# A change to a kernel

A Trainium2 kernel in raw Bass. Each change is traced through the code before it is run; then its result is given, and at the end why.

## The kernel

This version passes the check below. Parts that the changes do not touch are left out, as marked.

~~~python
from contextlib import ExitStack
import concourse.bass as bass
from concourse import mybir
F32 = mybir.dt.float32
BF16 = mybir.dt.bfloat16
U32 = mybir.dt.uint32
ALU = mybir.AluOpType
ACT = mybir.ActivationFunctionType
AX = mybir.AxisListType
P = 128
EPS = 1e-5
def build_layer(nc, xT, x, Wq, Wdown, bdown, Wup, Wout, biases, w_router, W1, b1, W2, out,
                x1_dram, score_dram, chosen_dram, proc_dram):
    N, D = out.shape
    H, DH = 16, D // 16
    L = Wdown.shape[1]
    F = W1.shape[1]
    S = 1024
    B = N // S
    TB = S // P
    K = S // 2
    SB_ = K // P
    KD = D // P
    FT = F // P
    PAIRS = H * H * DH
    ZROW = B * K
    TILES = B * TB
    QH_POOL = 9
    PG_POOL = 9
    SCALE = float(DH) ** -0.5
    with ExitStack() as ctx:
        def sb(name, shape, dt=F32):
            return ctx.enter_context(nc.sbuf_tensor(name, shape, dt))
        def ps(name):
            return ctx.enter_context(nc.psum_tensor(name, [P, 512], F32))
        def sem(name):
            return ctx.enter_context(nc.semaphore(name))
# ... lines 38 to 53 left out
        after = sb("after", [P, P])
# ... lines 55 to 82 left out
        rank_f = sb("rank_f", [P, TB])
        rank_u = sb("rank_u", [P, TB], U32)
        chosen = sb("chosen", [P, TB])
        route_f = sb("route_f", [P, TB])
        route = [sb(f"route{i}", [P, TB], U32) for i in range(3)]
        gate_exp = sb("gate_exp", [P, TB])
        gate = [sb(f"gate{i}", [P, TB]) for i in range(3)]
        slot_base = sb("slot_base", [P, 1])
        x1_batch = sb("x1_batch", [P, TB, D])
        chosen_x = sb("chosen_x", [P, SB_, D])
# ... lines 93 to 104 left out
        psQ, psKV, psO, psW, psF0, psF1, psP, psR = [ps(n) for n in
            ("psQ", "psKV", "psO", "psW", "psF0", "psF1", "psP", "psR")]
# ... lines 107 to 111 left out
        score_stored, row_loaded, batch_loaded = sem("score_stored"), sem("row_loaded"), sem("batch_loaded")
        chosen_scattered, chosen_loaded = sem("chosen_scattered"), sem("chosen_loaded")
        zero_stored = sem("zero_stored")
        proc_stored = [sem(f"proc_stored{i}") for i in range(2)]
        x1_back_loaded = [sem(f"x1_back_loaded{i}") for i in range(2)]
        out_stored = [sem(f"out_stored{i}") for i in range(2)]
        upd_gathered = [sem(f"upd_gathered{i}") for i in range(2)]
        passed = {"DVE": sem("dve_passed"), "Pool": sem("pool_passed"), "SP": sem("sp_passed")}
# ... lines 120 to 123 left out
        qk_pool, qk_dve, logits_ready = sem("qk_pool"), sem("qk_dve"), sem("logits_ready")
        max_ready, exp_ready = sem("max_ready"), sem("exp_ready")
        inv_ready, probs_ready = sem("inv_ready"), sem("probs_ready")
        pv_pool, pv_dve, oT_made, oT_copied = sem("pv_pool"), sem("pv_dve"), sem("oT_made"), sem("oT_copied")
# ... lines 128 to 130 left out
        gated_ready, z_ready, zstats_ready = sem("gated_ready"), sem("z_ready"), sem("zstats_ready")
        zmv_ready, zvar_ready, zrstd_ready = sem("zmv_ready"), sem("zvar_ready"), sem("zrstd_ready")
        out_ready = sem("out_ready")
        score_kept, compared, ranked = sem("score_kept"), sem("compared"), sem("ranked")
        rank_added = sem("rank_added")
        rank_step, routed, shifted_route, gate_exped = sem("rank_step"), sem("routed"), sem("shifted_route"), sem("gate_exped")
        chosenT_made, chosenT_copied = sem("chosenT_made"), sem("chosenT_copied")
        hid_made, hid_ready, proc_made, proc_ready = sem("hid_made"), sem("hid_ready"), sem("proc_made"), sem("proc_ready")
        def wait(eng, s, value):
            if not (isinstance(value, int) and value <= 0):
                eng.wait_ge(s, value)
        def wait_alone(eng, s, value):
            wait(eng, s, value)
            if not isinstance(value, int):
                eng.sem_inc(passed[eng.engine.name], 1)
        N_PROJ, N_REST = 5, 6
        N_ZERO = 1 + 2 * B * K // S
        QK, SM, PV, OUT, NORM = 1, 2, 3, 4, 5
        LAST = 3 * TB
        FIRST = 4
        def has(T, lag):
            return not isinstance(T, int) or 0 <= T - lag < TILES
        def batch(b, lag):
            return not isinstance(b, int) or 0 <= b - lag < B
        def program(eng, step):
            for b in range(FIRST):
                for t in range(TB):
                    step(b, t)
            with eng.Fori(FIRST, B) as b:
                for t in range(TB):
                    step(b, t)
            for b in range(B, B + 4):
                for t in range(TB):
                    step(b, t)
        def hidden_tiles(t):
            return (2 * t - 2, 2 * t - 1) if 1 <= t <= 4 else ()
        def slot_tiles(t):
            return {5: (0,), 6: (1,), 7: (2, 3)}.get(t, ())
        block = ctx.enter_context(nc.Block())
        @block.sync
        def _(sp):
            def load_xT(T, t):
                wait_alone(sp, lat_made, T - 3)
                wait_alone(sp, q_made, T - 3)
                sp.dma_start(xT_sb[:, t % 4, :, :], xT[bass.ds(T * P, P), :].rearrange("k (a n) -> k a n", a=KD)
                             ).then_inc(xT_loaded[t % 4], 16)
            sp.dma_start(wdown_sb[:], Wdown.rearrange("(a k) n -> k a n", a=KD)).then_inc(proj_loaded, 16)
            load_xT(0, 0)
            sp.dma_start(bdown_sb[:], bdown).then_inc(proj_loaded, 16)
            sp.dma_start(wq_sb[:], Wq.rearrange("(a k) n -> k a n", a=KD)).then_inc(proj_loaded, 16)
            sp.dma_start(bias_sb[:], biases).then_inc(proj_loaded, 16)
            sp.dma_start(wup_sb[:], Wup).then_inc(proj_loaded, 16)
# ... lines 183 to 195 left out
            def step(b, t):
                T = b * TB + t
                if has(T, 0):
                    load_xT(T + 2, t + 2)
                if has(T, OUT - 1):
                    i = T - OUT + 1
                    c = (t - OUT + 1) % 4
                    wait_alone(sp, resid_ready, i - 3)
                    sp.dma_start(x_sb[:, c, :], x[bass.ds(i * P, P), :]).then_inc(x_loaded[c], 16)
                if has(T, LAST):
                    f = T - LAST
                    wait_alone(sp, z_ready, f - 1)
                    sp.dma_start(x1_back[:, t % 2, :], x1_dram[bass.ds(f * P, P), :]
                                 ).then_inc(x1_back_loaded[t % 2], 16)
                if has(T, LAST + 2):
                    f = T - LAST - 2
                    wait_alone(sp, out_ready, f + 1)
                    sp.dma_start(out[bass.ds(f * P, P), :], out_sb[:, t % 2, :]).then_inc(out_stored[t % 2], 16)
                if has(T, NORM):
                    i = T - NORM
                    c = (t - NORM) % 4
                    wait_alone(sp, x1_ready, i + 1)
                    sp.dma_start(x1_dram[bass.ds(i * P, P), :], x1_sb[:, c, :]).then_inc(x1_stored[c], 16)
                if batch(b, 1) and t == 4:
                    wait_alone(sp, score_kept, b)
                    sp.dma_start(score_dram.rearrange("a (t p) -> (a p) t", p=P), score_old[:],
                                 allow_slow_non_contiguous=True).then_inc(score_stored, 16)
                    wait_alone(sp, score_stored, 16 * b)
                    wait_alone(sp, compared, TB * (b - 1))
                    sp.dma_start(score_row[:], score_dram.broadcast_to([P, S])).then_inc(row_loaded, 16)
                if batch(b, 1) and t == 5:
                    for c in range(4):
                        wait_alone(sp, x1_stored[c], 16 * TB // 4 * b)
                    wait_alone(sp, chosen_scattered, 16 * TB * (b - 1))
                    sp.dma_start(x1_batch[:], x1_dram[bass.ds((b - 1) * S, S), :].rearrange("(n p) d -> p n d", p=P)
                                 ).then_inc(batch_loaded, 16)
                if batch(b, 2) and t == 0:
                    wait_alone(sp, chosen_scattered, 16 * TB * (b - 1))
                    wait_alone(sp, chosenT_made, KD * (b - 2))
                    sp.dma_start(chosen_x[:], chosen_dram.rearrange("(s p) d -> p s d", p=P)
                                 ).then_inc(chosen_loaded, 16)
                if batch(b, 2):
                    if t == 5 and isinstance(b, int) and b == 2:
                        sp.wait_ge(zero_stored, 16 * N_ZERO)
                    for s in slot_tiles(t):
                        n = (b - 2) * SB_ + s
                        wait_alone(sp, proc_ready, n + 1)
                        sp.dma_start(proc_dram[bass.ds(n * P, P), :], proc_sb[:, s % 2, :]
                                     ).then_inc(proc_stored[s % 2], 16)
                if isinstance(b, int) and b == 0 and t == 0:
                    sp.wait_ge(dve_consts, 1)
                    sp.dma_start(proc_dram[ZROW:ZROW + 1, :], zero_rows[0:1, 0:D]).then_inc(zero_stored, 16)
                    rows = S // 2
                    for n in range(B * K // rows):
                        sp.dma_start(proc_dram[n * rows:(n + 1) * rows, :].rearrange("(p a) d -> p (a d)", p=P),
                                     zero_rows[:]).then_inc(zero_stored, 16)
            program(sp, step)
            for c in range(2):
                sp.wait_ge(out_stored[c], 16 * TILES // 2)
                sp.wait_ge(proc_stored[c], 16 * B * SB_ // 2)
                sp.wait_ge(xT_loaded[c], 16 * (TILES // 4 + 1))
            for c in range(4):
                sp.wait_ge(x1_stored[c], 16 * TILES // 4)
        @block.tensor
        def _(pe):
            def bias_rows(acc, n):
                pe.matmul(acc[:, 0:D], ones_parts[:], bias_parts[:, n * D:(n + 1) * D], start=True, stop=False)
            def step(b, t):
                T = b * TB + t
# ... lines 265 to 291 left out
                if has(T, 0):
                    wait(pe, lat_copied, T + 1)
                    pe.matmul(psKV[:], latT_sb[:], wup_sb[:], start=True, stop=True).then_inc(kv_made, 1)
                if batch(b, 2) and t == 1:
                    wait(pe, chosen_loaded, 16 * (b - 1))
                    wait(pe, hid_ready, (b - 2) * FT)
                    for a in range(KD):
                        for s in range(SB_):
                            mm = pe.transpose(psF[a][:, s * P:(s + 1) * P], chosen_x[:, s, a * P:(a + 1) * P], ident[:])
                        mm.then_inc(chosenT_made, 1)
                if batch(b, 2):
                    for f in hidden_tiles(t):
                        n = (b - 2) * FT + f
                        wait(pe, hid_ready, n - 1)
                        if f < 2:
                            wait(pe, chosenT_copied, KD * (b - 1))
                        for a in range(KD):
                            mm = pe.matmul(psF[f % 2][:], w1_sb[:, a, f * P:(f + 1) * P], chosenT[:, a, :],
                                           start=(a == 0), stop=(a == KD - 1))
                        mm.then_inc(hid_made, 1)
                    for s in slot_tiles(t):
                        n = (b - 2) * SB_ + s
                        wait(pe, hid_ready, (b - 1) * FT)
                        wait(pe, proc_ready, n)
                        bias_rows(psP, 2)
                        for f in range(FT):
                            mm = pe.matmul(psP[:, 0:D], hidT[:, f, s * P:(s + 1) * P], w2_sb[:, f, :],
                                           start=False, stop=(f == FT - 1))
                        mm.then_inc(proc_made, 1)
                if has(T, PV):
                    i = T - PV
                    u = (t - PV) % 2
                    wait(pe, oT_copied, i)
                    for a in range(KD):
                        for n, g in enumerate([*range(PG_POOL, H), *range(PG_POOL)]):
                            if a == 0 and n == 0:
                                wait(pe, pv_dve, i + 1)
                            if a == 0 and g == 0:
                                wait(pe, pv_pool, i + 1)
                            mm = pe.matmul(psO[:, a * P:(a + 1) * P],
                                           pv_prod[:, u, g * D + a * P:g * D + (a + 1) * P], ident[:],
                                           start=(n == 0), stop=(n == H - 1), is_transpose=True)
                    mm.then_inc(oT_made, 1)
                if batch(b, 1) and t in (4, 5):
                    for j in range(4 * t - 16, 4 * t - 12):
                        wait(pe, compared, TB * (b - 1) + j + 1)
                        if j == 0:
                            wait(pe, ranked, b - 1)
                        for n in range(TB):
                            mm = pe.matmul(psR[:, n:n + 1], beats[:, j % 2, n * P:(n + 1) * P], ones_col[:],
                                           start=(j == 0 and n == 0), stop=False, skip_group_check=True)
                        mm = pe.matmul(psR[:, j:j + 1], ties[:, j % 2, :], ones_col[:],
                                       start=False, stop=(j == TB - 1), skip_group_check=True)
                        mm.then_inc(rank_added, 1)
            pe.wait_ge(proj_loaded, 16 * N_PROJ)
            pe.wait_ge(consts_ready, 1)
# ... lines 348 to 350 left out
        def _(act):
            def step(b, t):
                T = b * TB + t
                if has(T, 0):
                    wait(act, lat_made, T + 1)
                    wait(act, kv_made, T)
                    nc.scalar.activation(latT_sb[0:L, :], psKV[0:L, 0:P], ACT.Identity, bias=bdown_sb[:]
                                         ).then_inc(lat_copied, 1)
                    wait(act, q_made, T + 1)
                    wait(act, qk_dve, T - 1)
                    wait(act, qk_pool, T - 1)
                    nc.scalar.activation(q_sb[:, t % 2, :], psQ[:, 0:D], ACT.Copy, scale=SCALE).then_inc(q_copied, 1)
                    wait(act, kv_made, T + 1)
                    wait(act, pv_dve, T - 3)
                    wait(act, pv_pool, T - 3)
                    nc.scalar.activation(kv_sb[:, t % 4, :], psKV[:], ACT.Copy).then_inc(kv_copied, 1)
                if batch(b, 1) and t == 5:
                    wait(act, score_kept, b)
                    wait(act, routed, b - 1)
                    nc.scalar.activation(gate_exp[:], score_old[:], ACT.Exp, scale=-1.0).then_inc(gate_exped, 1)
                if has(T, SM):
                    i = T - SM
                    wait(act, max_ready, i + 1)
                    wait(act, probs_ready, i)
                    for h in range(H):
                        e = nc.scalar.activation(expo[:, h * H:(h + 1) * H], logits[:, h * H:(h + 1) * H], ACT.Exp,
                                                 bias=neg_max[:, h:h + 1], accum_out=row_sum[:, h:h + 1])
                    e.then_inc(exp_ready, 1)
                if has(T, LAST):
                    f = T - LAST
                    wait(act, upd_gathered[t % 2], 16 * ((b - 3) * (TB // 2) + t // 2 + 1))
                    wait(act, shifted_route, 2 * (b - 1))
                    wait(act, z_ready, f)
                    nc.scalar.activation(upd_gated[:], upd[:, t % 2, :], ACT.Copy, scale=gate[2][:, t:t + 1]
                                         ).then_inc(gated_ready, 1)
                if batch(b, 2):
                    if t == 1:
                        for a in range(KD):
                            wait(act, chosenT_made, KD * (b - 2) + a + 1)
                            wait(act, hid_made, (b - 2) * FT)
                            nc.scalar.activation(chosenT[:, a, :], psF[a][:], ACT.Copy).then_inc(chosenT_copied, 1)
                    for f in hidden_tiles(t):
                        wait(act, hid_made, (b - 2) * FT + f + 1)
                        wait(act, proc_made, (b - 2) * SB_)
                        nc.scalar.activation(hidT[:, f, :], psF[f % 2][:], ACT.Gelu_apprx_tanh,
                                             bias=b1_sb[:, f:f + 1]).then_inc(hid_ready, 1)
                    for s in slot_tiles(t):
                        wait(act, proc_made, (b - 2) * SB_ + s + 1)
                        wait(act, proc_stored[s % 2], 16 * ((b - 2) * (SB_ // 2) + s // 2))
                        nc.scalar.activation(proc_sb[:, s % 2, :], psP[:, 0:D], ACT.Copy).then_inc(proc_ready, 1)
                if has(T, PV):
                    i = T - PV
                    wait(act, oT_made, i + 1)
                    wait(act, attn_made, i)
                    nc.scalar.activation(oT_sb[:], psO[:, 0:D].rearrange("p (a n) -> p a n", a=KD), ACT.Copy
                                         ).then_inc(oT_copied, 1)
            act.wait_ge(proj_loaded, 16 * N_PROJ)
            program(act, step)
        def heads(ap, h0, h1):
            return ap.rearrange("p (h d) -> p h d", h=H)[:, h0:h1, :].unsqueeze(2).broadcast_to([P, h1 - h0, H, DH])
        def qk_products(eng, t, h0, h1):
            u = t % 2
            keys = kv_sb[:, t % 4, :].rearrange("p (g e) -> p g e", g=H)[:, :, 0:DH]
            return eng.tensor_tensor(
                qk_prod[:, u, h0 * H * DH:h1 * H * DH].rearrange("p (h g d) -> p h g d", h=h1 - h0, g=H),
                heads(q_sb[:, u, :], h0, h1), keys.unsqueeze(1).broadcast_to([P, h1 - h0, H, DH]), ALU.mult)
        def pv_products(eng, t, g0, g1):
            u = t % 2
            weight = probs[:, u, :].rearrange("p (h g) -> p g h", h=H)[:, g0:g1, :]
            values = kv_sb[:, t % 4, :].rearrange("p (g e) -> p g e", g=H)[:, g0:g1, DH:2 * DH]
            return eng.tensor_tensor(
                pv_prod[:, u, g0 * H * DH:g1 * H * DH].rearrange("p (g h d) -> p g h d", g=g1 - g0, h=H),
                weight.unsqueeze(3).broadcast_to([P, g1 - g0, H, DH]),
                values.unsqueeze(2).broadcast_to([P, g1 - g0, H, DH]), ALU.mult)
        @block.gpsimd
        def _(pool):
# ... lines 427 to 437 left out
            def step(b, t):
                T = b * TB + t
                if has(T, PV):
                    i = T - PV
                    wait(pool, probs_ready, i + 1)
                    wait(pool, oT_made, i - 1)
                    pv_products(pool, t - PV, 0, PG_POOL).then_inc(pv_pool, 1)
                if has(T, LAST):
                    f = T - LAST
                    if t == 0:
                        for c in range(2):
                            wait(pool, proc_stored[c], (b - 2) * (16 * SB_ // 2))
                        wait(pool, zero_stored, 16 * N_ZERO)
                        wait(pool, shifted_route, 2 * (b - 1))
                    wait_alone(pool, gated_ready, f - 1)
                    pool.indirect_dma_start(upd[:, t % 2, :], None, proc_dram,
                                            bass.IndirectOffsetOnAxis(route[2][:, t:t + 1], 0)
                                            ).then_inc(upd_gathered[t % 2], 16)
                if has(T, QK):
                    i = T - QK
                    wait(pool, q_copied, i + 1)
                    wait(pool, kv_copied, i + 1)
                    wait(pool, logits_ready, 2 * (i - 1))
                    qk_products(pool, t - QK, 0, QH_POOL).then_inc(qk_pool, 1)
                if has(T, OUT):
                    i = T - OUT
                    wait(pool, var_ready, i + 1)
                    wait(pool, x1_ready, i)
                    pool.tensor_tensor(rstd[:], var_eps[:], minus_half[:], ALU.pow).then_inc(rstd_ready, 1)
                if has(T, LAST + 1):
                    f = T - LAST - 1
                    c = (t - 1) % 2
                    wait(pool, zvar_ready, f + 1)
                    wait(pool, out_ready, f - 1)
                    pool.tensor_tensor(z_rstd[:, c:c + 1], z_var_eps[:, c:c + 1], minus_half[:], ALU.pow
                                       ).then_inc(zrstd_ready, 1)
                if batch(b, 1) and t in (6, 7):
                    if t == 6:
                        wait(pool, routed, b)
                        wait(pool, batch_loaded, 16 * b)
                        wait_alone(pool, chosen_loaded, 16 * (b - 1))
                    for n in range(4 * t - 24, 4 * t - 20):
                        pool.indirect_dma_start(chosen_dram, bass.IndirectOffsetOnAxis(rank_u[:, n:n + 1], 0),
                                                x1_batch[:, n, :], None, bounds_check=K - 1, oob_is_err=False
                                                ).then_inc(chosen_scattered, 16)
            program(pool, step)
        @block.vector
        def _(dve):
# ... lines 486 to 500 left out
            dve.wait_ge(consts_ready, 1)
            def reduce_logits(u, h0, h1):
                return dve.tensor_reduce(
                    logits[:, h0 * H:h1 * H],
                    qk_prod[:, u, h0 * H * DH:h1 * H * DH].rearrange("p (n d) -> p n d", d=DH), AX.X, ALU.add)
            def step(b, t):
                T = b * TB + t
                if t == 0 and (batch(b, 2) or batch(b, 3)):
                    wait(dve, gated_ready, (b - 3) * TB)
                    for c in range(2):
                        wait(dve, upd_gathered[c], (b - 3) * (16 * TB // 2))
                    if batch(b, 3):
                        dve.tensor_copy(route[2][:], route[1][:])
                        dve.tensor_copy(gate[2][:], gate[1][:]).then_inc(shifted_route, 1)
                    else:
                        dve.memset(route[2][:], 0)
                        dve.memset(gate[2][:], 0.0).then_inc(shifted_route, 1)
                    if batch(b, 2):
                        dve.wait_ge(shifted_route, 2 * b - 3)
                        dve.tensor_copy(route[1][:], route[0][:])
                        dve.tensor_copy(gate[1][:], gate[0][:]).then_inc(shifted_route, 1)
                    else:
                        dve.wait_ge(shifted_route, 2 * b - 3)
                        dve.memset(gate[1][:], 0.0).then_inc(shifted_route, 1)
                if t == 0 and batch(b, 2) and batch(b, 1):
                    dve.tensor_scalar(slot_base[:], slot_base[:], float(K), None, ALU.add)
                if has(T, NORM):
                    i = T - NORM
                    c = (t - NORM) % 4
# ... lines 530 to 533 left out
                    dve.tensor_scalar(x1_sb[:, c, :], resid[:], mean_var[:, 0:1], rstd[:, 0:1],
                                      ALU.subtract, ALU.mult).then_inc(x1_ready, 1)
                if has(T, LAST + 2):
                    f = T - LAST - 2
                    wait(dve, zrstd_ready, f + 1)
                    wait(dve, out_stored[t % 2], 16 * ((b - 3) * (TB // 2) + (t - 2) // 2))
                    dve.tensor_scalar(out_sb[:, t % 2, :], z_sb[:, t % 2, :], z_mean_var[:, t % 2, 0:1],
                                      z_rstd[:, t % 2:t % 2 + 1], ALU.subtract, ALU.mult).then_inc(out_ready, 1)
                if has(T, NORM):
                    wait(dve, x1_ready, i + 1)
# ... lines 544 to 550 left out
                if batch(b, 1) and t == 4:
                    wait(dve, score_ready, TB * b)
                    wait(dve, score_stored, 16 * (b - 1))
                    wait(dve, gate_exped, b - 1)
                    wait(dve, compared, TB * (b - 1))
                    dve.tensor_copy(score_old[:], score_new[:]).then_inc(score_kept, 1)
                if has(T, SM):
                    i = T - SM
                    wait(dve, exp_ready, i)
                    wait(dve, qk_dve, i + 1)
                    reduce_logits((t - SM) % 2, QH_POOL, H).then_inc(logits_ready, 1)
                    wait(dve, qk_pool, i + 1)
                    reduce_logits((t - SM) % 2, 0, QH_POOL).then_inc(logits_ready, 1)
                    wait(dve, logits_ready, 2 * (i + 1))
                    dve.tensor_reduce(neg_max[:], logits[:].rearrange("p (h g) -> p h g", h=H), AX.X, ALU.max,
                                      negate=True).then_inc(max_ready, 1)
                if has(T, OUT):
# ... lines 568 to 571 left out
                    wait(dve, x1_ready, i)
                    dve.tensor_tensor(resid[:], psW[:, 0:D], x_sb[:, c, :], ALU.add).then_inc(resid_ready, 1)
                if has(T, PV):
                    i = T - PV
                    wait(dve, probs_ready, i + 1)
                    wait(dve, oT_made, i - 1)
                    pv_products(dve, t - PV, PG_POOL, H).then_inc(pv_dve, 1)
                if has(T, OUT):
                    i = T - OUT
                    wait(dve, resid_ready, i + 1)
                    dve.bn_stats(stats[:], resid[:]).then_inc(stats_ready, 1)
                if has(T, QK):
                    i = T - QK
                    wait(dve, q_copied, i + 1)
                    wait(dve, kv_copied, i + 1)
                    wait(dve, logits_ready, 2 * (i - 1))
                    qk_products(dve, t - QK, QH_POOL, H).then_inc(qk_dve, 1)
                if has(T, OUT):
                    i = T - OUT
                    wait_alone(dve, stats_ready, i + 1)
                    dve.bn_aggr(mean_var[:], stats[:]).then_inc(mv_ready, 1)
                if has(T, LAST):
                    f = T - LAST
                    u = t % 2
                    wait(dve, gated_ready, f + 1)
                    wait(dve, x1_back_loaded[u], 16 * ((b - 3) * (TB // 2) + t // 2 + 1))
                    wait(dve, out_ready, f - 1)
                    dve.scalar_tensor_tensor(out=z_sb[:, u, :], in0=x1_back[:, u, :], scalar=2.0, in1=upd_gated[:],
                                             op0=ALU.mult, op1=ALU.add).then_inc(z_ready, 1)
                if has(T, OUT):
                    wait(dve, mv_ready, T - OUT + 1)
                    dve.tensor_scalar(var_eps[:], mean_var[:, 1:2], EPS, None, ALU.add).then_inc(var_ready, 1)
                if has(T, LAST):
                    wait(dve, z_ready, f + 1)
# ... lines 606 to 610 left out
                    wait(dve, zrstd_ready, f - 1)
                    dve.tensor_scalar(z_var_eps[:, u:u + 1], z_mean_var[:, u, 1:2], EPS, None, ALU.add
                                      ).then_inc(zvar_ready, 1)
                if batch(b, 1) and t in (4, 5):
                    if t == 4:
                        wait(dve, row_loaded, 16 * b)
                    for j in range(4 * t - 16, 4 * t - 12):
                        own = score_old[:, j:j + 1]
                        wait(dve, rank_added, TB * (b - 1) + j - 1)
                        dve.tensor_scalar(beats[:, j % 2, 0:(j + 1) * P], score_row[:, 0:(j + 1) * P], own, None,
                                          ALU.is_lt)
# ... lines 622 to 624 left out
                        dve.scalar_tensor_tensor(out=ties[:, j % 2, :], in0=score_row[:, j * P:(j + 1) * P], scalar=own,
                                                 in1=after[:], op0=ALU.is_equal, op1=ALU.mult).then_inc(compared, 1)
                if has(T, SM):
                    i = T - SM
                    wait(dve, exp_ready, i + 1)
                    dve.reciprocal(row_inv[:], row_sum[:]).then_inc(inv_ready, 1)
                    wait(dve, inv_ready, i + 1)
                    wait(dve, pv_pool, i - 1)
                    wait(dve, pv_dve, i - 1)
                    dve.tensor_tensor(probs[:, (t - SM) % 2, :].rearrange("p (h g) -> p h g", h=H),
                                      expo[:].rearrange("p (h g) -> p h g", h=H),
                                      row_inv[:].unsqueeze(2).broadcast_to([P, H, H]), ALU.mult
                                      ).then_inc(probs_ready, 1)
                if batch(b, 1) and t == 5:
                    r = 5 * (b - 1)
                    wait(dve, rank_added, TB * b)
                    wait(dve, chosen_scattered, 16 * TB * (b - 1))
                    dve.tensor_copy(rank_f[:], psR[:, 0:TB]).then_inc(ranked, 1)
                    wait(dve, ranked, b)
                    dve.tensor_copy(rank_u[:], rank_f[:])
                    dve.tensor_scalar(chosen[:], rank_f[:], float(K), None, ALU.is_lt)
                    dve.tensor_scalar(route_f[:], rank_f[:], slot_base[:], None, ALU.add).then_inc(rank_step, 1)
                    wait(dve, rank_step, r + 1)
                    dve.tensor_tensor(route_f[:], route_f[:], chosen[:], ALU.mult).then_inc(rank_step, 1)
                    wait(dve, gate_exped, b)
                    dve.tensor_scalar(gate_exp[:], gate_exp[:], 1.0, None, ALU.add).then_inc(rank_step, 1)
                    wait(dve, rank_step, r + 2)
                    dve.tensor_scalar(route[0][:], route_f[:], float(ZROW), None, ALU.add).then_inc(rank_step, 1)
                    wait(dve, rank_step, r + 3)
                    dve.reciprocal(gate[0][:], gate_exp[:]).then_inc(rank_step, 1)
                    wait(dve, rank_step, r + 5)
                    dve.tensor_copy(chosen[:], rank_f[:]).then_inc(routed, 1)
            program(dve, step)
_WEIGHTS = ["Wq", "Wdown", "bdown", "Wup", "Wout", "biases", "w_router", "W1", "b1", "W2"]
def kernel(L0_attn_x, L0_attn_Wq, L0_attn_bq, L0_attn_Wdown, L0_attn_bdown, L0_attn_Wup, L0_attn_bup, L0_attn_Wout,
           L0_attn_bout, L0_ffn_w_router, L0_ffn_W1, L0_ffn_b1, L0_ffn_W2, L0_ffn_b2):
    import numpy as np
    import concourse.bacc as bacc
    from concourse.bass_utils import run_bass_kernel_spmd
    Bn, Sn, Dn = L0_attn_x.shape
    x = np.asarray(L0_attn_x).reshape(Bn * Sn, Dn)
    xT = x.reshape(Bn * Sn // P, P, Dn // P, P).transpose(0, 3, 2, 1).reshape(Bn * Sn, Dn)
    pad = np.zeros((2 * P, Dn), x.dtype)
    arrays = {
        "xT": np.ascontiguousarray(np.concatenate([xT, pad])), "x": np.ascontiguousarray(np.concatenate([x, pad])),
        "Wq": L0_attn_Wq, "Wdown": L0_attn_Wdown,
        "biases": np.concatenate([np.asarray(v) for v in (L0_attn_bq, L0_attn_bout, L0_ffn_b2)])[None, :],
        "bdown": np.asarray(L0_attn_bdown)[:, None],
        "Wup": np.concatenate([np.asarray(L0_attn_Wup), np.asarray(L0_attn_bup)[None, :]]),
        "Wout": L0_attn_Wout, "w_router": np.asarray(L0_ffn_w_router)[None, :],
        "W1": L0_ffn_W1, "b1": np.asarray(L0_ffn_b1).reshape(-1, P).T, "W2": L0_ffn_W2,
    }
    arrays = {k: np.ascontiguousarray(v) for k, v in arrays.items()}
    nc = bacc.Bacc("TRN2", target_bir_lowering=False, num_devices=1)
    ap = {k: nc.dram_tensor(k, v.shape, mybir.dt.from_np(v.dtype), kind="ExternalInput").ap()
          for k, v in arrays.items()}
    out = nc.dram_tensor("out", (Bn * Sn, Dn), F32, kind="ExternalOutput").ap()
    x1_dram = nc.dram_tensor("x1_dram", (Bn * Sn, Dn), F32, kind="Internal").ap()
    score_dram = nc.dram_tensor("score_dram", (1, Sn), F32, kind="Internal").ap()
    chosen_dram = nc.dram_tensor("chosen_dram", (Sn // 2, Dn), F32, kind="Internal").ap()
    proc_dram = nc.dram_tensor("proc_dram", (Bn * Sn // 2 + 1, Dn), F32, kind="Internal").ap()
    build_layer(nc, ap["xT"], ap["x"], *[ap[k] for k in _WEIGHTS], out, x1_dram, score_dram, chosen_dram, proc_dram)
    r = run_bass_kernel_spmd(nc, [arrays], core_ids=[0])
    return r.results[0]["out"].reshape(Bn, Sn, Dn)
~~~

## The check

Each version is built for the chip and then run in the instruction-level simulator with its race detector on. The run must end, and the outputs must be finite and agree with the reference within bounds. A version can fail by a data race, a semaphore race, a deadlock, NaN or inf, wrong values, a read of memory that it has not written, or a refusal by the build. The simulator fills memory that was never written with NaN and refuses most reads of bytes that still belong to an earlier tile. The race detector takes semaphore waits and drains, with what follows from them, as order. Queue order serves between TensorE's matmuls and transposes, except in the row-tile case below; on another engine it does not order a compute instruction's write after an earlier compute instruction's read, whatever the distance. It also counts as data races, when nothing orders them, two engines on one PSUM bank and 32-partition quadrant, reads included; two matmuls from different row tiles of one tiling mode into one bank and quadrant; and two Pool instructions in which different Q7 cores both read or both write the same 16 partitions, the cores being counted from each operand's start partition. A wait on an engine's compute instruction covers its earlier compute instructions. Most reads of SBUF or PSUM bytes last written under another tensor's name are refused, padding included.

## Change 1, to the kernel above

~~~diff
--- before.py
+++ after.py
@@ -25,8 +25,8 @@
     PAIRS = H * H * DH
     ZROW = B * K
     TILES = B * TB
-    QH_POOL = 9
-    PG_POOL = 9
+    QH_POOL = (10, 7, 7, 8, 10, 10, 10, 10)
+    PG_POOL = (10, 8, 8, 8, 10, 11, 11, 11)
     SCALE = float(DH) ** -0.5
     with ExitStack() as ctx:
         def sb(name, shape, dt=F32):
@@ -146,8 +146,8 @@
         N_PROJ, N_REST = 5, 6
         N_ZERO = 1 + 2 * B * K // S
         QK, SM, PV, OUT, NORM = 1, 2, 3, 4, 5
-        LAST = 3 * TB
-        FIRST = 4
+        LAST = 4 * TB
+        FIRST = 5
         def has(T, lag):
             return not isinstance(T, int) or 0 <= T - lag < TILES
         def batch(b, lag):
@@ -159,13 +159,17 @@
             with eng.Fori(FIRST, B) as b:
                 for t in range(TB):
                     step(b, t)
-            for b in range(B, B + 4):
+            for b in range(B, B + 5):
                 for t in range(TB):
                     step(b, t)
         def hidden_tiles(t):
-            return (2 * t - 2, 2 * t - 1) if 1 <= t <= 4 else ()
+            return {6: (2, (0, 1)), 7: (2, (2, 3)), 0: (3, (4, 5)), 1: (3, (6, 7))}.get(t, (2, ()))
         def slot_tiles(t):
-            return {5: (0,), 6: (1,), 7: (2, 3)}.get(t, ())
+            return (t - 2,) if 2 <= t <= 5 else ()
+        def compared_tiles(t):
+            return (2 * t - 8, 2 * t - 7) if t >= 4 else ()
+        def scattered_tiles(t):
+            return {1: (0, 1, 2), 2: (3, 4, 5), 3: (6, 7)}.get(t, ())
         block = ctx.enter_context(nc.Block())
         @block.sync
         def _(sp):
@@ -223,22 +227,22 @@
                     wait_alone(sp, score_stored, 16 * b)
                     wait_alone(sp, compared, TB * (b - 1))
                     sp.dma_start(score_row[:], score_dram.broadcast_to([P, S])).then_inc(row_loaded, 16)
+                if batch(b, 2) and t == 4:
+                    wait_alone(sp, chosen_scattered, 16 * TB * (b - 1))
+                    wait_alone(sp, chosenT_made, KD * (b - 2))
+                    sp.dma_start(chosen_x[:], chosen_dram.rearrange("(s p) d -> p s d", p=P)
+                                 ).then_inc(chosen_loaded, 16)
                 if batch(b, 1) and t == 5:
                     for c in range(4):
                         wait_alone(sp, x1_stored[c], 16 * TB // 4 * b)
                     wait_alone(sp, chosen_scattered, 16 * TB * (b - 1))
                     sp.dma_start(x1_batch[:], x1_dram[bass.ds((b - 1) * S, S), :].rearrange("(n p) d -> p n d", p=P)
                                  ).then_inc(batch_loaded, 16)
-                if batch(b, 2) and t == 0:
-                    wait_alone(sp, chosen_scattered, 16 * TB * (b - 1))
-                    wait_alone(sp, chosenT_made, KD * (b - 2))
-                    sp.dma_start(chosen_x[:], chosen_dram.rearrange("(s p) d -> p s d", p=P)
-                                 ).then_inc(chosen_loaded, 16)
-                if batch(b, 2):
-                    if t == 5 and isinstance(b, int) and b == 2:
+                if batch(b, 3):
+                    if t == 2 and isinstance(b, int) and b == 3:
                         sp.wait_ge(zero_stored, 16 * N_ZERO)
                     for s in slot_tiles(t):
-                        n = (b - 2) * SB_ + s
+                        n = (b - 3) * SB_ + s
                         wait_alone(sp, proc_ready, n + 1)
                         sp.dma_start(proc_dram[bass.ds(n * P, P), :], proc_sb[:, s % 2, :]
                                      ).then_inc(proc_stored[s % 2], 16)
@@ -292,26 +296,28 @@
                 if has(T, 0):
                     wait(pe, lat_copied, T + 1)
                     pe.matmul(psKV[:], latT_sb[:], wup_sb[:], start=True, stop=True).then_inc(kv_made, 1)
-                if batch(b, 2) and t == 1:
+                if batch(b, 2) and t == 5:
                     wait(pe, chosen_loaded, 16 * (b - 1))
                     wait(pe, hid_ready, (b - 2) * FT)
                     for a in range(KD):
                         for s in range(SB_):
                             mm = pe.transpose(psF[a][:, s * P:(s + 1) * P], chosen_x[:, s, a * P:(a + 1) * P], ident[:])
                         mm.then_inc(chosenT_made, 1)
-                if batch(b, 2):
-                    for f in hidden_tiles(t):
-                        n = (b - 2) * FT + f
+                lag, hidden = hidden_tiles(t)
+                if batch(b, lag):
+                    for f in hidden:
+                        n = (b - lag) * FT + f
                         wait(pe, hid_ready, n - 1)
                         if f < 2:
-                            wait(pe, chosenT_copied, KD * (b - 1))
+                            wait(pe, chosenT_copied, KD * (b - lag + 1))
                         for a in range(KD):
                             mm = pe.matmul(psF[f % 2][:], w1_sb[:, a, f * P:(f + 1) * P], chosenT[:, a, :],
                                            start=(a == 0), stop=(a == KD - 1))
                         mm.then_inc(hid_made, 1)
+                if batch(b, 3):
                     for s in slot_tiles(t):
-                        n = (b - 2) * SB_ + s
-                        wait(pe, hid_ready, (b - 1) * FT)
+                        n = (b - 3) * SB_ + s
+                        wait(pe, hid_ready, (b - 2) * FT)
                         wait(pe, proc_ready, n)
                         bias_rows(psP, 2)
                         for f in range(FT):
@@ -323,7 +329,7 @@
                     u = (t - PV) % 2
                     wait(pe, oT_copied, i)
                     for a in range(KD):
-                        for n, g in enumerate([*range(PG_POOL, H), *range(PG_POOL)]):
+                        for n, g in enumerate([*range(PG_POOL[t], H), *range(PG_POOL[t])]):
                             if a == 0 and n == 0:
                                 wait(pe, pv_dve, i + 1)
                             if a == 0 and g == 0:
@@ -332,8 +338,8 @@
                                            pv_prod[:, u, g * D + a * P:g * D + (a + 1) * P], ident[:],
                                            start=(n == 0), stop=(n == H - 1), is_transpose=True)
                     mm.then_inc(oT_made, 1)
-                if batch(b, 1) and t in (4, 5):
-                    for j in range(4 * t - 16, 4 * t - 12):
+                if batch(b, 1) and t >= 4:
+                    for j in compared_tiles(t):
                         wait(pe, compared, TB * (b - 1) + j + 1)
                         if j == 0:
                             wait(pe, ranked, b - 1)
@@ -378,25 +384,28 @@
                     e.then_inc(exp_ready, 1)
                 if has(T, LAST):
                     f = T - LAST
-                    wait(act, upd_gathered[t % 2], 16 * ((b - 3) * (TB // 2) + t // 2 + 1))
-                    wait(act, shifted_route, 2 * (b - 1))
+                    wait(act, upd_gathered[t % 2], 16 * ((b - 4) * (TB // 2) + t // 2 + 1))
+                    wait(act, shifted_route, 2 * (b - 3))
                     wait(act, z_ready, f)
                     nc.scalar.activation(upd_gated[:], upd[:, t % 2, :], ACT.Copy, scale=gate[2][:, t:t + 1]
                                          ).then_inc(gated_ready, 1)
                 if batch(b, 2):
-                    if t == 1:
+                    if t == 5:
                         for a in range(KD):
                             wait(act, chosenT_made, KD * (b - 2) + a + 1)
                             wait(act, hid_made, (b - 2) * FT)
                             nc.scalar.activation(chosenT[:, a, :], psF[a][:], ACT.Copy).then_inc(chosenT_copied, 1)
-                    for f in hidden_tiles(t):
-                        wait(act, hid_made, (b - 2) * FT + f + 1)
-                        wait(act, proc_made, (b - 2) * SB_)
+                lag, hidden = hidden_tiles(t)
+                if batch(b, lag):
+                    for f in hidden:
+                        wait(act, hid_made, (b - lag) * FT + f + 1)
+                        wait(act, proc_made, (b - lag) * SB_)
                         nc.scalar.activation(hidT[:, f, :], psF[f % 2][:], ACT.Gelu_apprx_tanh,
                                              bias=b1_sb[:, f:f + 1]).then_inc(hid_ready, 1)
+                if batch(b, 3):
                     for s in slot_tiles(t):
-                        wait(act, proc_made, (b - 2) * SB_ + s + 1)
-                        wait(act, proc_stored[s % 2], 16 * ((b - 2) * (SB_ // 2) + s // 2))
+                        wait(act, proc_made, (b - 3) * SB_ + s + 1)
+                        wait(act, proc_stored[s % 2], 16 * ((b - 3) * (SB_ // 2) + s // 2))
                         nc.scalar.activation(proc_sb[:, s % 2, :], psP[:, 0:D], ACT.Copy).then_inc(proc_ready, 1)
                 if has(T, PV):
                     i = T - PV
@@ -441,14 +450,14 @@
                     i = T - PV
                     wait(pool, probs_ready, i + 1)
                     wait(pool, oT_made, i - 1)
-                    pv_products(pool, t - PV, 0, PG_POOL).then_inc(pv_pool, 1)
+                    pv_products(pool, t - PV, 0, PG_POOL[t]).then_inc(pv_pool, 1)
                 if has(T, LAST):
                     f = T - LAST
                     if t == 0:
                         for c in range(2):
-                            wait(pool, proc_stored[c], (b - 2) * (16 * SB_ // 2))
+                            wait(pool, proc_stored[c], (b - 3) * (16 * SB_ // 2))
                         wait(pool, zero_stored, 16 * N_ZERO)
-                        wait(pool, shifted_route, 2 * (b - 1))
+                        wait(pool, shifted_route, 2 * (b - 3))
                     wait_alone(pool, gated_ready, f - 1)
                     pool.indirect_dma_start(upd[:, t % 2, :], None, proc_dram,
                                             bass.IndirectOffsetOnAxis(route[2][:, t:t + 1], 0)
@@ -458,7 +467,7 @@
                     wait(pool, q_copied, i + 1)
                     wait(pool, kv_copied, i + 1)
                     wait(pool, logits_ready, 2 * (i - 1))
-                    qk_products(pool, t - QK, 0, QH_POOL).then_inc(qk_pool, 1)
+                    qk_products(pool, t - QK, 0, QH_POOL[t]).then_inc(qk_pool, 1)
                 if has(T, OUT):
                     i = T - OUT
                     wait(pool, var_ready, i + 1)
@@ -471,12 +480,12 @@
                     wait(pool, out_ready, f - 1)
                     pool.tensor_tensor(z_rstd[:, c:c + 1], z_var_eps[:, c:c + 1], minus_half[:], ALU.pow
                                        ).then_inc(zrstd_ready, 1)
-                if batch(b, 1) and t in (6, 7):
-                    if t == 6:
-                        wait(pool, routed, b)
-                        wait(pool, batch_loaded, 16 * b)
-                        wait_alone(pool, chosen_loaded, 16 * (b - 1))
-                    for n in range(4 * t - 24, 4 * t - 20):
+                if batch(b, 2) and scattered_tiles(t):
+                    if t == 1:
+                        wait(pool, routed, b - 1)
+                        wait(pool, batch_loaded, 16 * (b - 1))
+                        wait_alone(pool, chosen_loaded, 16 * (b - 2))
+                    for n in scattered_tiles(t):
                         pool.indirect_dma_start(chosen_dram, bass.IndirectOffsetOnAxis(rank_u[:, n:n + 1], 0),
                                                 x1_batch[:, n, :], None, bounds_check=K - 1, oob_is_err=False
                                                 ).then_inc(chosen_scattered, 16)
@@ -505,25 +514,42 @@
                     qk_prod[:, u, h0 * H * DH:h1 * H * DH].rearrange("p (n d) -> p n d", d=DH), AX.X, ALU.add)
             def step(b, t):
                 T = b * TB + t
-                if t == 0 and (batch(b, 2) or batch(b, 3)):
-                    wait(dve, gated_ready, (b - 3) * TB)
+                if t == 0 and (batch(b, 3) or batch(b, 4)):
+                    wait(dve, gated_ready, (b - 4) * TB)
                     for c in range(2):
-                        wait(dve, upd_gathered[c], (b - 3) * (16 * TB // 2))
-                    if batch(b, 3):
+                        wait(dve, upd_gathered[c], (b - 4) * (16 * TB // 2))
+                    if batch(b, 4):
                         dve.tensor_copy(route[2][:], route[1][:])
                         dve.tensor_copy(gate[2][:], gate[1][:]).then_inc(shifted_route, 1)
                     else:
                         dve.memset(route[2][:], 0)
                         dve.memset(gate[2][:], 0.0).then_inc(shifted_route, 1)
-                    if batch(b, 2):
-                        dve.wait_ge(shifted_route, 2 * b - 3)
+                    wait(dve, shifted_route, 2 * b - 5)
+                    if batch(b, 3):
                         dve.tensor_copy(route[1][:], route[0][:])
                         dve.tensor_copy(gate[1][:], gate[0][:]).then_inc(shifted_route, 1)
                     else:
-                        dve.wait_ge(shifted_route, 2 * b - 3)
                         dve.memset(gate[1][:], 0.0).then_inc(shifted_route, 1)
-                if t == 0 and batch(b, 2) and batch(b, 1):
-                    dve.tensor_scalar(slot_base[:], slot_base[:], float(K), None, ALU.add)
+                if batch(b, 2) and t == 0:
+                    r = 5 * (b - 2)
+                    wait(dve, rank_added, TB * (b - 1))
+                    wait(dve, chosen_scattered, 16 * TB * (b - 2))
+                    wait(dve, shifted_route, 2 * (b - 2))
+                    dve.tensor_copy(rank_f[:], psR[:, 0:TB]).then_inc(ranked, 1)
+                    wait(dve, ranked, b - 1)
+                    dve.tensor_copy(rank_u[:], rank_f[:])
+                    dve.tensor_scalar(chosen[:], rank_f[:], float(K), None, ALU.is_lt)
+                    dve.tensor_scalar(route_f[:], rank_f[:], slot_base[:], None, ALU.add).then_inc(rank_step, 1)
+                    wait(dve, rank_step, r + 1)
+                    dve.tensor_tensor(route_f[:], route_f[:], chosen[:], ALU.mult).then_inc(rank_step, 1)
+                    wait(dve, gate_exped, b - 1)
+                    dve.tensor_scalar(gate_exp[:], gate_exp[:], 1.0, None, ALU.add).then_inc(rank_step, 1)
+                    wait(dve, rank_step, r + 2)
+                    dve.tensor_scalar(route[0][:], route_f[:], float(ZROW), None, ALU.add).then_inc(rank_step, 1)
+                    wait(dve, rank_step, r + 3)
+                    dve.reciprocal(gate[0][:], gate_exp[:]).then_inc(rank_step, 1)
+                    wait(dve, rank_step, r + 5)
+                    dve.tensor_scalar(slot_base[:], slot_base[:], float(K), None, ALU.add).then_inc(routed, 1)
                 if has(T, NORM):
                     i = T - NORM
                     c = (t - NORM) % 4
@@ -536,7 +562,7 @@
                 if has(T, LAST + 2):
                     f = T - LAST - 2
                     wait(dve, zrstd_ready, f + 1)
-                    wait(dve, out_stored[t % 2], 16 * ((b - 3) * (TB // 2) + (t - 2) // 2))
+                    wait(dve, out_stored[t % 2], 16 * ((b - 4) * (TB // 2) + (t - 2) // 2))
                     dve.tensor_scalar(out_sb[:, t % 2, :], z_sb[:, t % 2, :], z_mean_var[:, t % 2, 0:1],
                                       z_rstd[:, t % 2:t % 2 + 1], ALU.subtract, ALU.mult).then_inc(out_ready, 1)
                 if has(T, NORM):
@@ -558,9 +584,9 @@
                     i = T - SM
                     wait(dve, exp_ready, i)
                     wait(dve, qk_dve, i + 1)
-                    reduce_logits((t - SM) % 2, QH_POOL, H).then_inc(logits_ready, 1)
+                    reduce_logits((t - SM) % 2, QH_POOL[t - 1], H).then_inc(logits_ready, 1)
                     wait(dve, qk_pool, i + 1)
-                    reduce_logits((t - SM) % 2, 0, QH_POOL).then_inc(logits_ready, 1)
+                    reduce_logits((t - SM) % 2, 0, QH_POOL[t - 1]).then_inc(logits_ready, 1)
                     wait(dve, logits_ready, 2 * (i + 1))
                     dve.tensor_reduce(neg_max[:], logits[:].rearrange("p (h g) -> p h g", h=H), AX.X, ALU.max,
                                       negate=True).then_inc(max_ready, 1)
@@ -575,7 +601,7 @@
                     i = T - PV
                     wait(dve, probs_ready, i + 1)
                     wait(dve, oT_made, i - 1)
-                    pv_products(dve, t - PV, PG_POOL, H).then_inc(pv_dve, 1)
+                    pv_products(dve, t - PV, PG_POOL[t], H).then_inc(pv_dve, 1)
                 if has(T, OUT):
                     i = T - OUT
                     wait(dve, resid_ready, i + 1)
@@ -585,7 +611,7 @@
                     wait(dve, q_copied, i + 1)
                     wait(dve, kv_copied, i + 1)
                     wait(dve, logits_ready, 2 * (i - 1))
-                    qk_products(dve, t - QK, QH_POOL, H).then_inc(qk_dve, 1)
+                    qk_products(dve, t - QK, QH_POOL[t], H).then_inc(qk_dve, 1)
                 if has(T, OUT):
                     i = T - OUT
                     wait_alone(dve, stats_ready, i + 1)
@@ -594,7 +620,7 @@
                     f = T - LAST
                     u = t % 2
                     wait(dve, gated_ready, f + 1)
-                    wait(dve, x1_back_loaded[u], 16 * ((b - 3) * (TB // 2) + t // 2 + 1))
+                    wait(dve, x1_back_loaded[u], 16 * ((b - 4) * (TB // 2) + t // 2 + 1))
                     wait(dve, out_ready, f - 1)
                     dve.scalar_tensor_tensor(out=z_sb[:, u, :], in0=x1_back[:, u, :], scalar=2.0, in1=upd_gated[:],
                                              op0=ALU.mult, op1=ALU.add).then_inc(z_ready, 1)
@@ -611,10 +637,10 @@
                     wait(dve, zrstd_ready, f - 1)
                     dve.tensor_scalar(z_var_eps[:, u:u + 1], z_mean_var[:, u, 1:2], EPS, None, ALU.add
                                       ).then_inc(zvar_ready, 1)
-                if batch(b, 1) and t in (4, 5):
+                if batch(b, 1) and t >= 4:
                     if t == 4:
                         wait(dve, row_loaded, 16 * b)
-                    for j in range(4 * t - 16, 4 * t - 12):
+                    for j in compared_tiles(t):
                         own = score_old[:, j:j + 1]
                         wait(dve, rank_added, TB * (b - 1) + j - 1)
                         dve.tensor_scalar(beats[:, j % 2, 0:(j + 1) * P], score_row[:, 0:(j + 1) * P], own, None,
@@ -635,25 +661,6 @@
                                       expo[:].rearrange("p (h g) -> p h g", h=H),
                                       row_inv[:].unsqueeze(2).broadcast_to([P, H, H]), ALU.mult
                                       ).then_inc(probs_ready, 1)
-                if batch(b, 1) and t == 5:
-                    r = 5 * (b - 1)
-                    wait(dve, rank_added, TB * b)
-                    wait(dve, chosen_scattered, 16 * TB * (b - 1))
-                    dve.tensor_copy(rank_f[:], psR[:, 0:TB]).then_inc(ranked, 1)
-                    wait(dve, ranked, b)
-                    dve.tensor_copy(rank_u[:], rank_f[:])
-                    dve.tensor_scalar(chosen[:], rank_f[:], float(K), None, ALU.is_lt)
-                    dve.tensor_scalar(route_f[:], rank_f[:], slot_base[:], None, ALU.add).then_inc(rank_step, 1)
-                    wait(dve, rank_step, r + 1)
-                    dve.tensor_tensor(route_f[:], route_f[:], chosen[:], ALU.mult).then_inc(rank_step, 1)
-                    wait(dve, gate_exped, b)
-                    dve.tensor_scalar(gate_exp[:], gate_exp[:], 1.0, None, ALU.add).then_inc(rank_step, 1)
-                    wait(dve, rank_step, r + 2)
-                    dve.tensor_scalar(route[0][:], route_f[:], float(ZROW), None, ALU.add).then_inc(rank_step, 1)
-                    wait(dve, rank_step, r + 3)
-                    dve.reciprocal(gate[0][:], gate_exp[:]).then_inc(rank_step, 1)
-                    wait(dve, rank_step, r + 5)
-                    dve.tensor_copy(chosen[:], rank_f[:]).then_inc(routed, 1)
             program(dve, step)
 _WEIGHTS = ["Wq", "Wdown", "bdown", "Wup", "Wout", "biases", "w_router", "W1", "b1", "W2"]
 def kernel(L0_attn_x, L0_attn_Wq, L0_attn_bq, L0_attn_Wdown, L0_attn_bdown, L0_attn_Wup, L0_attn_bup, L0_attn_Wout,
~~~

### Trace

1. Hunks in order.
 - `QH_POOL` and `PG_POOL` become 8-tuples indexed by t.
 - `LAST` goes from 24 to 32, `FIRST` to 5, and the tail to `B + 5`.
 - `hidden_tiles` returns a lag and tiles. `slot_tiles` is reshaped; `compared_tiles` and `scattered_tiles` are new.
 - SP: the `chosen_x` load moves to t=4; `proc_dram` stores move to lag 3, t 2–5.
 - PE: transposes move to t=5 (psF0/psF1), hidden matmuls to t 6, 7, 0, 1, slots (psP) to lag 3; the pv split is by t; ranks (psR) go two per step.
 - ACT: the same moves, and `shifted_route` is awaited at `2 * (b - 3)`.
 - Pool: the splits, gather waits at `b - 3`, scatters at lag 2, t 1–3.
 - DVE: the shift moves to lags 3 and 4; the rank block moves to t=0 with lag 2; `slot_base` is bumped at its end; reduce splits use `QH_POOL[t - 1]`; compares go two per step; the old block is removed.

2. Splits. Do producer and reducer agree on tile i? The product runs in step i+1 with `QH_POOL[t]`, the reduce in step i+2 with `QH_POOL[t - 1]`. At t=0 the index is -1, entry 7, which is the product's t=7. The changing border in `qk_prod` is covered by `wait(..., logits_ready, 2 * (i - 1))`: both reduces of tile i-2 are done. For pv, Pool, DVE and PE all use `PG_POOL[t]` in the same step; PE meets g = `PG_POOL[t]` first behind `pv_dve` and g=0 behind `pv_pool`, and rewrites wait for `oT_made, i - 1`. Sizes stay within 16 heads.

3. Program range. B is not printed as a number. With B above 5, the steps 0–4, 5..B-1 and B..B+4 are each run once. The last output step is T = TILES+33, inside TILES+39. In the loop b is at least 5, so lag 4 and `LAST + 2` are valid.

4. Ranks. For batch b, j = 0..7 run at t 4–7, two each. DVE in batch b+1, t=0 (call it b') waits `rank_added, TB * (b' - 1)`: for b'=2 that is 8, the total after batch 1. `ranked` becomes b'-1, and PE's j=0 in batch b' waits `ranked, b' - 1`, so psR is read before it is started again, and read only after all writes. `gate_exped, b - 1` is supplied at t=5 of the previous batch; ACT's next `gate_exp` write waits `routed, b - 1`, incremented at t=0 of that batch. No cycle: PE's rank work ending step 7 needs `compared` from DVE's step 7 only. `rank_u` is rewritten behind `chosen_scattered, 16 * TB * (b - 2)`, all earlier scatters.

5. `slot_base` is bumped after use, behind `rank_step, r + 5`, whose later increments cover the `route_f` read. The next use follows `wait(dve, ranked, ...)` on a later DVE instruction, so the write is covered. Batch 0 uses the initial value, as before.

6. Scatter and load. At b=2, Pool t=1 waits `routed` 1, `batch_loaded` 16, `chosen_loaded` 0, and scatters 3+3+2 = 8 tiles. SP t=4 waits `chosen_scattered` 128, then loads. At t=5 SP overwrites `x1_batch` behind the same 128. At b=3 the scatter waits `chosen_loaded` 16, the load of b=2. Closed in both directions.

7. MLP. At b=2, t=5 the transposes wait `hid_ready` 0; tiles 0–3 follow at t 6, 7, tiles 4–7 at b=3, t 0, 1. Slots at b=3 wait `hid_ready, (b - 2) * FT` = 8 tiles' worth if FT=8. The next transposes at b=3, t=5 wait `hid_ready` FT. `hidT` at b=3, t=6 waits `proc_made` SB_, reached at t=5. `proc_sb` waits the matching `proc_stored`. The zero fill is awaited at b=3, t=2, before the first store. Pool's gather at b=4 waits `proc_stored` (b-3)·32, exactly batch 0's stores.

8. The route shift. Now it runs for b=3 and up, two increments a batch. At b=3: `memset` of `route[2]` and `gate[2]` gives 1, the copy to `route[1]`/`gate[1]` gives 2. At b=4: `dve.tensor_copy(route[2][:], route[1][:])` and the gate copy give 3, the next pair 4. So the total after the shift in batch b is 2(b-2). DVE's own `wait(dve, shifted_route, 2 * b - 5)` fits this (3 at b=4), and so does `wait(dve, shifted_route, 2 * (b - 2))` before `route[0]` is rewritten.

9. What does the reader wait for? Batch 0 is ranked at b=2, reaches `route[1]` at b=3 and `route[2]` at b=4, where LAST = 32 gathers with it. Pool at b=4, t=0 has `wait(pool, shifted_route, 2 * (b - 3))`, value 2. That is met by batch 3's shift. The copy into `route[2]` that it needs gives 3. In the old code the total was 2(b-1) and the wait was 2(b-1), so the current shift was included.

10. Could another wait order Pool's gather after DVE's b=4 copy? In step T=32 Pool has waited `probs_ready, i + 1` with i=29; those probs are made in DVE's SM of step 31, before the copy. `oT_made, i - 1` is older. `proc_stored` traces to batch 3, t 2–5. `zero_stored` is from the start. `gated_ready, f - 1` is -1 and is skipped. None follows from DVE's step 32. In the other direction DVE's copy waits `gated_ready, (b - 4) * TB` and `upd_gathered` at 0 for b=4: both skipped. Hence the indirect DMA's read of `route[2][:, 0:1]` and the DVE write of `route[2]` are unordered. The Trainium skill states that engines run independently and synchronise only through semaphores.

11. ACT carries the same low value. While SM runs, `wait(act, max_ready, i + 1)` of step T comes earlier in ACT's step and is incremented after DVE's shift, so `gate[2]` is covered. In the tail, at b=B+1 and up, SM is gone and that cover goes too.

12. Weighing: places 2–7 close. The Pool gather at b=4, t=0 against `dve.tensor_copy(route[2][:], route[1][:])` has no ordering on any schedule, so the race detector should report it. Stale routes, hence wrong values, are only a possible second effect, and the race is met first. Nothing points to a hang, since the wait is too low and not too high. The forecast is a data race.

Verdict before the run: it fails with a data race (chance of passing: 3 in 100).

### Result

The version failed with a data race.

~~~text
RaceCondition: Single-core race (core 0)
READ(route2) without proper synchronization with prior op WRITE(route2) which is DVE instruction #508, but this READ is only synchronized with DVE instructions through #507.
Prior Instruction I-8906 : DVE TensorCopy out=[dt.uint32@route2_set:[[8, 128], [1, 8]]] in=[dt.uint32@route1_set:[[8, 128], [1, 8]]] 
Current Instruction I-6981 :  PL DMACopy out=[dt.float32@upd_set:[[512, 128], [1, 256]]] in=[dt.float32@proc_dram_set:[[256, 4097], [1, 256]], dt.uint32@route2_set:[[8, 128], [1, 1]], R[Pool_last_index_6979]] queue=qPoolDynamic mode=Copy oob_is_err=True cce_op=AluOpType.bypass single_packet=False ant_dge_precooked=False  update:S[upd_gathered0]+=16
~~~

## Trying a fix

Steps 9 and 10 found this: Pool's I-6981 reads `route2` knowing DVE only through #507, while #508, I-8906, copies `route[1]` into it. Both reader waits must take `2 * (b - 2)`, step 8's total; ACT's read of `gate[2]` has step 11's same slip.

~~~diff
--- before.py
+++ after.py
@@ -386,5 +386,5 @@
                     f = T - LAST
                     wait(act, upd_gathered[t % 2], 16 * ((b - 4) * (TB // 2) + t // 2 + 1))
-                    wait(act, shifted_route, 2 * (b - 3))
+                    wait(act, shifted_route, 2 * (b - 2))
                     wait(act, z_ready, f)
                     nc.scalar.activation(upd_gated[:], upd[:, t % 2, :], ACT.Copy, scale=gate[2][:, t:t + 1]
@@ -458,5 +458,5 @@
                             wait(pool, proc_stored[c], (b - 3) * (16 * SB_ // 2))
                         wait(pool, zero_stored, 16 * N_ZERO)
-                        wait(pool, shifted_route, 2 * (b - 3))
+                        wait(pool, shifted_route, 2 * (b - 2))
                     wait_alone(pool, gated_ready, f - 1)
                     pool.indirect_dma_start(upd[:, t % 2, :], None, proc_dram,
~~~

At b=4 the waits ask for 4, and DVE's t=0 shift raises the count from 2 to 4, so both copies come first. The total is still reached at b=B+3, where the `gate[1]` memset gives the second increment. The shift waits only for gathers and gating of earlier batches, so no cycle arises. The remaining risk is a second fault, hidden so far, in the moved rank block or the left-out lines; a pass is likely. Chance of passing: 90 in 100.

The patched version passed the check.

The run confirms that no race, hang or wrong value is left under the check; it was not run on a chip. The patch cures the fault. Pool waits slightly longer than it needs: 2b-5 already follows the `route[2]` copy. Once Pool waits, `upd_gathered` also orders ACT behind the shift, so the ACT hunk, untested alone, may be spare. In the forecast, "The shift waits only for gathers and gating" is false: it also has `wait(dve, shifted_route, 2 * b - 5)`.

## Why change 1 failed

The deciding rule is the Trainium skill's: engines run in parallel and are ordered only through semaphores. Before the change the wait 2(b-1) equalled the total after the current shift, which protected both reads. A chip could gather with the previous batch's routes, at b=4 the zeros of `dve.memset(route[2][:], 0)`, and give wrong values (not run).

The trace in hindsight. The forecast was right, by the right cause. Steps 8 to 10 decided it, and they hold. Step 7 took FT=8 as an assumption; `hidden_tiles` listing tiles 0 to 7 agrees. The result settles step 10. Step 11's ACT read of `gate[2]` in the tail was not reported; recounted with B=8 (4097 rows of `proc_dram`), at b=9 the wait is 12 while the `gate[2]` copy gives 13 and `z_ready` 40 dates from step 71, so it stands in the failing version (not run). It hangs on the same fault in Pool: ACT also waits `upd_gathered` for the gather of its tile, and with Pool's wait at 14 that gather follows the copy. The patched version has 14 in both places.

To carry over. When a pipeline stage is moved to a later batch, recount each semaphore from its new first increment and check that every consumer is ordered after the copy it reads, by a wait that reaches that copy's value and not one shift earlier, or through another wait that follows from it.
